# A change to a kernel

A Trainium2 kernel in Tile. Each change is traced through the code before it is run; then its result is given, and at the end why.

## The inputs

The reference program's inputs, by name, type and shape:

~~~text
x: float32 [8, 256, 512]
ctx_2048: float32 [8, 256, 512]
L0_xattn_Wq: float32 [512, 512]
L0_xattn_Wk: float32 [128, 512]
L0_xattn_Wv: float32 [128, 512]
L0_xattn_Wfc: float32 [512, 512]
L0_xattn_bfc: float32 [512]
L0_ffn_gate_w: float32 [32, 512]
L0_ffn_Wg: float32 [32, 512, 192]
L0_ffn_Wu: float32 [32, 512, 192]
L0_ffn_Wd: float32 [32, 192, 512]
L0_ffn_cWg: float32 [16, 512, 128]
L0_ffn_cWu: float32 [16, 512, 128]
L0_ffn_cWd: float32 [16, 128, 512]
~~~

## The kernel

This version passes the check below. Parts that the changes do not touch are left out, as marked.

~~~python
from functools import partial
from contextlib import ExitStack, nullcontext
import concourse.bass as bass
import concourse.tile as tile
from concourse import mybir
from concourse.ap import dram_disjoint_views
from concourse.masks import make_identity
from concourse._compat import with_exitstack
F32 = mybir.dt.float32
I32 = mybir.dt.int32
U32 = mybir.dt.uint32
AF = mybir.ActivationFunctionType
ALU = mybir.AluOpType
AX = mybir.AxisListType
P = 128
B, S, E = 8, 256, 512
HEADS, GROUPS, HD = 32, 8, 16
NT = B * S // P
KC = E // P
NE, NCH, TOPK = 32, 16, 4
SMALL_SCALE = 0.05
LN_EPS = 1e-5
AHEAD, AHEAD_OF = 2, B - 2
CAPS = [352] + [320] * 3 + [304] * 4 + [288] * 4 + [272] * 5 + [256] * 2 + [240] * 6
CAPS += [224] * 3 + [208, 192, 160, 128]
RANKS = [len(CAPS) - 1, len(CAPS) - 2] + list(range(len(CAPS) - 2))
SHARES = [CAPS[r] for r in RANKS]
NS = (max(CAPS) + P - 1) // P
HALF, QUARTER = P // 2, P // 4
WARM = 24
MAXT = B * S
NO_ONE = NS * P
class InOrder:
    def __init__(self, tc, engine):
        self.tc, self.engine, self.last = tc, engine, None
    def __getattr__(self, name):
        instruction = getattr(self.engine, name)
        def issue(*args, **kwargs):
            this = instruction(*args, **kwargs)
            if self.last is not None:
                self.tc.add_manual_dep(
                    this.ins, self.last.ins.name,
                    mybir.DependencyInfo(mybir.DependencyClass.NoSync, mybir.DependencyReason.SCHED_ONLY),
                    reason="its slot comes later",
                )
            self.last = this
            return this
        return issue
@with_exitstack
def xattn_moe(ctx: ExitStack, tc, x, ctxT, wqT, wkT, wvT, wfcT, bfc, gateT, wx, ws, out):
    nc = tc.nc
    pe, dve, act = (InOrder(tc, e) for e in (nc.tensor, nc.vector, nc.scalar))
    const = ctx.enter_context(tc.tile_pool(name="const", bufs=1))
    small = ctx.enter_context(tc.tile_pool(name="small", bufs=4))
    xn_all = nc.dram_tensor("xn_all", (B * S + NO_ONE, E), F32, kind="Internal").ap()
    lists = nc.dram_tensor("lists", (NE * MAXT, 2), F32, kind="Internal").ap()
    tbl_i = nc.dram_tensor("tbl_i", (P, 2), I32, kind="Internal").ap()
    tbl_f = nc.dram_tensor("tbl_f", (P, 1), F32, kind="Internal").ap()
    list_views = dram_disjoint_views(lists, NT * TOPK)
    ident = const.tile([P, P], F32, tag="ident", name="ident")
    make_identity(nc, ident)
    ones = const.tile([P, P], F32, tag="ones", name="ones")
    dve.memset(ones, 1.0)
    taken = const.tile([P, NE], F32, tag="taken", name="taken")
    dve.memset(taken, 0.0)
    block = const.tile([P, 2], F32, tag="block", name="block")
    free = const.tile([P, 2], F32, tag="free", name="free")
# ... lines 68 to 71 left out
    mhalf = const.tile([P, 1], F32, tag="mhalf", name="mhalf")
    nc.gpsimd.memset(mhalf, -0.5)
    gate_sb = const.tile([P, KC, NE], F32, tag="gate", name="gate_sb")
    fills = []
    def counting(name, n, step, per_partition, base=0):
        i = const.tile([P, n], I32, tag=f"{name}_i", name=f"{name}_i")
        nc.gpsimd.iota(i, [[step, n]], base=base, channel_multiplier=per_partition)
        f = const.tile([P, n], F32, tag=f"{name}_f", name=f"{name}_f")
        fills.append(lambda: dve.tensor_copy(f, i))
        return i, f
    token_i = const.tile([P, NT], I32, tag="token", name="token_i")
    nc.gpsimd.iota(token_i, [[P, NT]], base=NO_ONE, channel_multiplier=1)
    _, part_f = counting("part", 1, 0, 1)
    _, col_f = counting("col", P, 1, 0)
    iota_e = col_f[:, :NE]
    _, base_f = counting("base", NE, MAXT, 0)
    _, edge_f = counting("edge", MAXT // P, P, 0)
    earlier = const.tile([P, P], F32, tag="earlier", name="earlier")
    fills.append(lambda: dve.tensor_scalar(earlier, col_f, part_f, None, ALU.is_gt))
    nothing = const.tile([P, E], F32, tag="nothing", name="nothing")
    ys = ctx.enter_context(tc.tile_pool(name="ys", bufs=1))
    ls = ctx.enter_context(tc.tile_pool(name="ls", bufs=6))
    no_one = const.tile([NE, NO_ONE, 2], F32, tag="no_one", name="no_one")
    caps = const.tile([P, NE], F32, tag="caps", name="caps")
    units = [
        [const.tile([P, NS * P], F32, tag=f"{n}{i}", name=f"{n}{i}") for n in "atb"]
        for i in range(2)
    ]
    def fill():
        for f in fills:
            f()
        for i in range(NE):
            if i == 0 or CAPS[i] != CAPS[i - 1]:
                nc.gpsimd.memset(caps[:, i:], float(CAPS[i]))
        for u in units[0] + units[1]:
            nc.gpsimd.memset(u, 0.0)
    def fill_blanks():
        dve.memset(nothing, 0.0)
        dve.memset(no_one, 0.0)
        nc.gpsimd.iota(
            no_one[:, :, 0].bitcast(I32), [[1, NO_ONE]], base=0, channel_multiplier=0
        )
    with ExitStack() as att:
        a6 = att.enter_context(tc.tile_pool(name="a6", bufs=6))
        aq = att.enter_context(tc.tile_pool(name="aq", bufs=3))
        a2 = att.enter_context(tc.tile_pool(name="a2", bufs=2))
        a3 = att.enter_context(tc.tile_pool(name="a3", bufs=3))
        aw = att.enter_context(tc.tile_pool(name="aw", bufs=1))
        bw = att.enter_context(tc.tile_pool(name="bw", bufs=1))
        b3 = att.enter_context(tc.tile_pool(name="b3", bufs=3))
        b2 = att.enter_context(tc.tile_pool(name="b2", bufs=2))
        ax = att.enter_context(tc.tile_pool(name="ax", bufs=8))
        ps_s = att.enter_context(tc.tile_pool(name="ps_s", bufs=1, space=bass.MemoryType.PSUM))
        ps_t = att.enter_context(tc.tile_pool(name="ps_t", bufs=1, space=bass.MemoryType.PSUM))
        ps_m = att.enter_context(tc.tile_pool(name="ps_m", bufs=4, space=bass.MemoryType.PSUM))
        acc = {}
        def statistics(src, n):
            st = small.tile([P, 6], F32, tag="st", name=f"st{n}")
            latest["seen"] = dve.bn_stats(st, src)
            mv = small.tile([P, 2], F32, tag="mv", name=f"mv{n}")
            dve.bn_aggr(mv, st)
            ve = small.tile([P, 1], F32, tag="ve", name=f"ve{n}")
            dve.tensor_scalar(ve, mv[:, 1:2], LN_EPS, None, ALU.add)
            rstd = small.tile([P, 1], F32, tag="rstd", name=f"rstd{n}")
            latest["rstd"] = nc.gpsimd.tensor_tensor(rstd, ve, mhalf, ALU.pow)
            return mv, rstd
        def scaled(dst, src, of):
            mv, rstd = of
            latest["scaled"] = dve.tensor_scalar(
                dst, src, mv[:, 0:1], rstd, ALU.subtract, ALU.mult
            )
        later = []
        def hold(load):
            if passed:
                tc.add_manual_dep(
                    load.ins, passed[-1].ins.name,
                    mybir.DependencyInfo(mybir.DependencyClass.Sync, mybir.DependencyReason.DATA),
                    reason="earlier loads go first",
                )
        passed, latest = [], {}
        def load_x(b):
            for t in (2 * b, 2 * b + 1):
                acc[t] = ax.tile([P, E], F32, tag="acc", name=f"acc{t}")
                hold(nc.sync.dma_start(out=acc[t], in_=x[t * P : (t + 1) * P, :]))
        def load_ctx(b, queue=nc.sync):
            t = b3.tile([P, KC, S], F32, tag="ctx", name=f"ctx_{b}")
            latest["load"] = queue.dma_start(
                out=t, in_=ctxT[b].rearrange("p (kc n) -> p kc n", kc=KC)
            )
            return t
        wq_sb = bw.tile([P, KC, E], F32, tag="wq", name="wq_sb")
        wk_sb = bw.tile([P, KC, P], F32, tag="wk", name="wk_sb")
        wv_sb = bw.tile([P, KC, P], F32, tag="wv", name="wv_sb")
        wfc_sb = aw.tile([P, KC, E], F32, tag="wfc", name="wfc_sb")
        bfc_sb = aw.tile([P, E], F32, tag="bfc", name="bfc_sb")
        for t, queue in ((0, nc.sync), (1, nc.scalar)):
            acc[t] = ax.tile([P, E], F32, tag="acc", name=f"acc{t}")
# ... lines 169 to 172 left out
        with tc.issue_after(latest["load"].ins):
            act.activation(small.tile([P, 1], F32, tag="warm", name="warm"), ones[:, :1], AF.Exp)
        pm = ps_m.tile([P, KC, P], F32, tag="pm", name="pm_warm")
        for i in range(WARM):
            pe.transpose(pm[:, i % KC, :], ident, ident)
        mixers = [aw.tile([P, 2, GROUPS, 32], F32, tag=f"va{i}", name=f"va{i}") for i in range(3)]
        def clear_values():
            clear = nc.gpsimd.memset(mixers[0], 0.0)
            tc.add_manual_dep(
# ... lines 182 to 207 left out
        def norm(t):
            xns[t] = b2.tile([P, E], F32, tag=f"xn{t % 2}", name=f"xn_{t}")
            of = statistics(acc[t], f"a{t}")
            def scale():
                scaled(xns[t], acc[t], of)
                nc.gpsimd.tensor_tensor(acc[t], acc[t], bfc_sb, ALU.add)
            later.append(scale)
        def project(b):
            xT = b2.tile([P, KC, S], F32, tag="xT", name=f"xT_{b}")
            qT = [aq.tile([P, KC, S], F32, tag=f"qT{r}", name=f"qT_{b}_{r}") for r in range(2)]
            kT = a2.tile([P, 2, S], F32, tag="kT", name=f"kT_{b}")
            k1 = b3.tile([P, 2, S], F32, tag="k1", name=f"k1_{b}")
# ... lines 220 to 222 left out
            def turn_x(i):
                t = 2 * b + i
                pm = ps_m.tile([P, KC, P], F32, tag="pm", name=f"pmx_{t}")
                for c in range(KC):
                    pe.transpose(pm[:, c, :], xns[t][:, c * P : (c + 1) * P], ident)
                (dve.tensor_copy if t == 1 else act.copy)(xT[:, :, i * P : (i + 1) * P], pm)
            def keys():
                pm = ps_m.tile([P, S], F32, tag="pm", name=f"pmk_{b}")
# ... lines 231 to 238 left out
                def bare():
                    for r in range(2):
                        act.activation(kT[:, r, :], pm, AF.Copy, scale=block[:, r : r + 1])
                def with_ones():
                    act.activation(
                        k1[:, 0, :], pm, AF.Identity, scale=block[:, 0:1], bias=free[:, 0:1]
                    )
                    dve.tensor_scalar(
                        k1[:, 1, :], pm, block[:, 1:2], free[:, 1:2], ALU.mult, ALU.add
                    )
# ... lines 249 to 253 left out
            def values():
                pm = ps_m.tile([P, 2, P], F32, tag="pm", name=f"pmv_{b}")
                for i in range(2):
                    for kc in range(KC):
                        pe.matmul(
                            pm[:, i, :],
                            lhsT=c_sb[:, kc, i * P : (i + 1) * P],
                            rhs=wv_sb[:, kc, :],
                            start=(kc == 0),
                            stop=(kc == KC - 1),
                        )
                act.copy(v[:, :, :, :HD], pm.rearrange("p i (g d) -> p i g d", d=HD))
            def queries(c):
                pm = ps_m.tile([P, S], F32, tag="pm", name=f"pmq_{b}_{c}")
                for kc in range(KC):
                    pe.matmul(
                        pm,
                        lhsT=wq_sb[:, kc, c * P : (c + 1) * P],
                        rhs=xT[:, kc, :],
                        start=(kc == 0),
                        stop=(kc == KC - 1),
                    )
                for r in range(2):
                    act.activation(qT[r][:, c, :], pm, AF.Copy, scale=1.0 / HD**0.5)
# ... lines 278 to 283 left out
        def scores(k, i):
# ... lines 285 to 287 left out
            if i == 0:
                maxima[k] = a2.tile([P, 2, 2, 2, 4], F32, tag="mx", name=f"mx_{k}")
            home = ps_t if 8 * k + i < LAG and i % 2 else ps_s
            sc = home.tile([P, 2, 2, S], F32, tag="st" if home is ps_t else "sc", name=f"sc_{k}_{i}")
# ... lines 292 to 305 left out
        def shift(k):
# ... lines 307 to 309 left out
            pm = ps_m.tile([16, 2, P], F32, tag="pm", name=f"pmn_{k}")
# ... lines 311 to 314 left out
            mT = a2.tile([16, S], F32, tag="mT", name=f"mT_{k}")
# ... lines 316 to 322 left out
        weights = {}
        def soft(k, i):
# ... lines 325 to 327 left out
            pT = a6.tile([P, 2, 2 * S], F32, tag="pT", name=f"pT_{k}_{i}")
            weights[k, r, kh, hf] = pT
            home = ps_s if 8 * k + i + LAG >= 16 * B and i % 2 else ps_t
            st = home.tile([P, 2, 2 * S], F32, tag="sc" if home is ps_s else "st", name=f"st_{k}_{i}")
# ... lines 332 to 342 left out
        def mix(k, r):
            b, c = divmod(k, 2)
            v = ready[b][3]
            po = ps_m.tile([P, 2 * S], F32, tag="pm", name=f"po_{k}_{r}")
# ... lines 347 to 355 left out
            os = a2.tile([P, 2, S], F32, tag="os", name=f"os_{k}_{r}")
            act.copy(os.rearrange("p j q -> p (j q)"), po)
            mixed[k, r] = os
        def unturn(k, r):
            b, c = divmod(k, 2)
            os = mixed.pop((k, r))
            if (c, r) == (0, 0):
                mixed[b] = a2.tile([P, 2, 2, 2, 2, 4, HD], F32, tag="o", name=f"o_{b}")
            pm = ps_m.tile([P, 2, 2, 4, 32], F32, tag="pm", name=f"pmu_{k}_{r}")
# ... lines 365 to 371 left out
            rr = small.tile([P, 2, 8], F32, tag="rr", name=f"rr_{k}_{r}")
# ... lines 373 to 381 left out
        def finish(t):
            o = mixed[t // 2][:, t % 2].rearrange("p c r j g d -> p (c r j g d)")
            box = {"o": o}
            def turn():
                pm = ps_m.tile([P, KC, P], F32, tag="pm", name=f"pmo_{t}")
                for c in range(KC):
                    pe.transpose(pm[:, c, :], box["o"][:, c * P : (c + 1) * P], ident)
                oT = a2.tile([P, KC, P], F32, tag="oT", name=f"oT_{t}")
                act.copy(oT, pm)
                box["oT"] = oT
            def fc(h):
                half = slice(h * (E // 2), (h + 1) * (E // 2))
                pm = ps_m.tile([P, E // 2], F32, tag="pm", name=f"pmf_{t}_{h}")
# ... lines 395 to 405 left out
                row = box["row"] = a3.tile([P, E], F32, tag="row", name=f"row_{t}")
                def stats():
                    of = statistics(acc[t], f"f{t}")
                    act.dma_start(out=out[NO_ONE + t * P :][:P], in_=acc[t])
                    def scale():
                        scaled(row, acc[t], of)
                        later.append(
                            lambda: act.dma_start(out=xn_all[NO_ONE + t * P :][:P], in_=row)
                        )
                    later.append(scale)
                later.append(stats)
            def turn_h():
                pm = ps_m.tile([P, KC, P], F32, tag="pm", name=f"pmh_{t}")
                for c in range(KC):
                    pe.transpose(pm[:, c, :], box["row"][:, c * P : (c + 1) * P], ident)
                hT = a2.tile([P, KC, P], F32, tag="hT", name=f"hT_{t}")
                act.copy(hT, pm)
                box["hT"] = hT
            def route():
                pm = ps_m.tile([P, NE], F32, tag="pm", name=f"pmr_{t}")
# ... lines 426 to 433 left out
                lg = small.tile([P, NE], F32, tag="lg", name=f"lg_{t}")
                dve.tensor_copy(lg, pm)
                top = small.tile([P, 8], F32, tag="top", name=f"top_{t}")
                dve.max(top, lg)
                which = small.tile([P, 8], U32, tag="which", name=f"which_{t}")
                dve.max_index(which, top, lg)
                nmx = small.tile([P, 1], F32, tag="nmx", name=f"nmx_{t}")
                dve.tensor_scalar(nmx, top[:, 0:1], -1.0, None, ALU.mult)
                ex = small.tile([P, TOPK], F32, tag="ex", name=f"ex_{t}")
                wsum = small.tile([P, 1], F32, tag="wsum", name=f"wsum_{t}")
# ... lines 444 to 448 left out
                e4 = small.tile([P, TOPK], F32, tag="e4", name=f"e4_{t}")
                dve.tensor_copy(e4, which[:, :TOPK])
                hot = small.tile([P, TOPK, NE], F32, tag="hot", name=f"hot_{t}")
# ... lines 452 to 457 left out
                sel = small.tile([P, NE], F32, tag="sel", name=f"sel_{t}")
                dve.tensor_reduce(sel, hot.rearrange("p k e -> p e k"), AX.X, ALU.add)
                box.update(hot=hot, sel=sel, ex=ex, wsum=wsum)
            def place():
                hot, sel, ex = box["hot"], box["sel"], box["ex"]
                pm = ps_m.tile([P, NE], F32, tag="pm", name=f"pmp_{t}")
                pe.matmul(pm, lhsT=ones, rhs=taken, start=True, stop=False)
                pe.matmul(pm, lhsT=earlier, rhs=sel, start=False, stop=True)
                place = small.tile([P, NE], F32, tag="place", name=f"place_{t}")
                dve.tensor_tensor(place, pm, base_f, ALU.add)
                dve.tensor_tensor(taken, taken, sel, ALU.add)
                ent = small.tile([P, TOPK, 2], F32, tag="ent", name=f"ent_{t}")
# ... lines 470 to 472 left out
                rw = small.tile([P, 1], F32, tag="rw", name=f"rw_{t}")
# ... lines 474 to 478 left out
                slot = small.tile([P, TOPK], F32, tag="slot", name=f"slot_{t}")
                dve.tensor_reduce(slot, hot, AX.X, ALU.add)
                slot_i = small.tile([P, TOPK], I32, tag="slot_i", name=f"slot_i_{t}")
# ... lines 482 to 493 left out
        def ranked(name, took=None):
            pm = ps_m.tile([NE, 1], F32, tag="pm", name=f"pm_{name}")
# ... lines 496 to 498 left out
            pr = ps_m.tile([NE, NE], F32, tag="pm", name=f"pm_{name}s")
# ... lines 500 to 502 left out
            count = const.tile([NE, 1], F32, tag=name, name=name)
            dve.tensor_copy(count, pm)
            key = const.tile([NE, 1], F32, tag="key", name=f"key_{name}")
# ... lines 506 to 508 left out
            more = const.tile([NE, NE], F32, tag="more", name=f"more_{name}")
# ... lines 510 to 513 left out
            def rest():
                rank = const.tile([NE, 1], F32, tag="rank", name=f"rank_{name}")
                dve.tensor_reduce(rank, more, AX.X, ALU.add)
                at_rank = const.tile([NE, NE], F32, tag="at_rank", name=f"at_rank_{name}")
                dve.tensor_scalar(at_rank, iota_e[:NE], rank, None, ALU.is_equal)
                return count, rank, at_rank
            return rest
        first_ones = {}
        def count_ahead():
            first_ones["ranks"] = ranked("so_far")
        def rank_ahead():
            count, rank, at_rank = first_ones["ranks"]()
            done = const.tile([NE, 1], F32, tag="done", name="done_ahead")
            dve.tensor_scalar(done, rank, float(AHEAD), None, ALU.is_lt)
            dve.scalar_tensor_tensor(done, count, float(S), done, ALU.min, ALU.mult)
            took = const.tile([NE, NE], F32, tag="took", name="took")
            dve.tensor_scalar(took, ident[:NE, :NE], done, -1.0, ALU.mult, ALU.mult)
            first_ones.update(at_rank=at_rank, done=done, took=took)
        def choose_ahead():
            pm = ps_m.tile([1, NE], F32, tag="pm", name="pm_ahead")
            pe.matmul(pm, lhsT=part_f[:NE], rhs=first_ones["at_rank"], start=True, stop=True)
            order = const.tile([1, AHEAD], I32, tag="order_ahead", name="order_ahead")
            dve.tensor_copy(order, pm[:, :AHEAD])
            first_ones["order"] = order
        def fetch_ahead():
# ... lines 539 to 544 left out
            for n, e in enumerate(experts):
                li = const.tile([P, S // P, 2], F32, tag=f"li_ahead{n}", name=f"li_ahead{n}")
# ... lines 547 to 551 left out
            for n, e in enumerate(experts):
                def load(tile, source, lo, hi):
                    nc.sync.dma_start(
                        out=tile[:, : hi - lo],
                        in_=source[bass.ds(e, 1), :, lo:hi].rearrange("o p n -> (o p) n"),
                    )
                    return tile
                def flat(pool, tag, size, of):
                    return pool.tile([P, size], F32, tag=tag, name=f"{of}_ahead{n}")
# ... lines 561 to 580 left out
                us = [us[:, kc * 2 * P : (kc + 1) * 2 * P] for kc in range(KC)]
                first_ones["weights", n] = up, us, wa, wt, wb
        def gather_ahead():
            for n in range(AHEAD):
                rows = [b2.tile([P, E], F32, tag=f"xn{j}", name=f"ahead{n}_{j}") for j in range(2)]
                for j in range(2):
                    nc.gpsimd.indirect_dma_start(
                        out=rows[j],
                        out_offset=None,
                        in_=xn_all[: NO_ONE + AHEAD_OF * S],
                        in_offset=bass.IndirectOffsetOnAxis(
                            ap=first_ones["li", n][:, j, 0:1].bitcast(I32), axis=0
                        ),
                    )
                first_ones["rows", n] = rows
        def ahead(n):
            a, at, b = units[n]
            up, us, wa, wt, wb = first_ones["weights", n]
            rows, li = first_ones["rows", n], first_ones["li", n]
            half = KC // 2
            xT = [ax.tile([P, half, S], F32, tag="acc", name=f"xT_ahead{n}_0")]
            xT.append(
                nothing.rearrange("p (c n) -> p c n", c=half) if n
                else ax.tile([P, half, S], F32, tag="acc", name=f"xT_ahead{n}_1")
            )
            sums = {}
            steps = {}
            def turn(kc):
                pm = ps_m.tile([P, S], F32, tag="pm", name=f"pmt_ahead{n}_{kc}")
                for j in range(2):
                    pe.transpose(
                        pm[:, j * P : (j + 1) * P], rows[j][:, kc * P : (kc + 1) * P], ident
                    )
                dst = xT[kc // half][:, kc % half, :]
                if n or kc % 2:
                    act.copy(dst, pm)
                else:
                    dve.tensor_copy(dst, pm)
            def sum_of(name):
                if n:
                    return ps_m.tile([P, S], F32, tag="pm", name=f"pm_ahead{n}_{name}")
                if name in ("g", "us"):
                    pool, tag = (ps_s, "sc") if name == "g" else (ps_t, "st")
                    sums["home"] = pool.tile([P, 4, S], F32, tag=tag, name=f"home_{name}")
                return sums["home"][:, {"g": 0, "u": 1, "ug": 2, "gs": 3, "us": 0}[name], :]
            def product(name, cols):
                sums[name] = sum_of(name)
                for kc in range(KC):
                    pe.matmul(
                        sums[name], lhsT=cols[kc], rhs=xT[kc // half][:, kc % half, :],
                        start=(kc == 0), stop=(kc == KC - 1),
                    )
            def gated():
                sg = b3.tile([P, 2, S], F32, tag="k1", name=f"sg_ahead{n}")
                act.activation(sg[:, 0, :], sums["g"], AF.Silu)
                dve.tensor_tensor(a[:, :S], sg[:, 0, :], sums["u"], ALU.mult)
                steps["sg"] = sg
            def gated_tail():
                st = steps["sg"][:HALF, 1, :]
                act.activation(st, sums["ug"][HALF:], AF.Silu)
                for j in range(2):
                    tok = slice(j * P, (j + 1) * P)
                    dve.tensor_tensor(
                        at[j * HALF : (j + 1) * HALF, tok], st[:, tok], sums["ug"][:HALF, tok],
                        ALU.mult,
                    )
            def gated_small():
                ss = steps["sg"][:, 0, :]
                act.activation(ss, sums["gs"], AF.Silu)
                dve.scalar_tensor_tensor(
                    b[:, :S], ss, SMALL_SCALE, sums["us"], ALU.mult, ALU.mult
                )
            def second():
                toks = [slice(j * P, (j + 1) * P) for j in range(2)]
                py = [ps_m.tile([P, E], F32, tag="pm", name=f"py_ahead{n}_{j}") for j in range(2)]
# ... lines 656 to 663 left out
                for j in range(2):
                    y = ys.tile([P, E], F32, tag=f"y{n}{j}", name=f"y_ahead{n}_{j}")
# ... lines 666 to 678 left out
        LAG = 10
# ... lines 680 to 726 left out
        def put_off():
            now = later[:]
            later.clear()
            for step in now:
                step()
# ... lines 732 to 773 left out
        for s in range(16 * B + LAG + 6):
# ... lines 775 to 786 left out
            if s in idle:
                pm = ps_m.tile([P, KC, P], F32, tag="pm", name=f"idle_{s}")
                for c in range(idle[s]):
                    pe.transpose(pm[:, c % KC, :], ident, ident)
            if s == 18:
# ... lines 792 to 799 left out
                hold(nc.sync.dma_start(
                    out=xn_all[:NO_ONE, :].rearrange("(j p) r -> p j r", p=P),
                    in_=nothing.unsqueeze(1).to_broadcast([P, NS, E]),
                ))
# ... lines 804 to 811 left out
        def ending(i, name):
            last[i][name]()
            put_off()
            put_off()
# ... lines 816 to 833 left out
        count, _, at_rank = ranked("count", first_ones["took"])()
        early[0]["gs"]()
        pm = ps_m.tile([1, NE], F32, tag="pm", name="pm_order")
        pe.matmul(pm, lhsT=part_f[:NE], rhs=at_rank, start=True, stop=True)
        pr = ps_m.tile([1, NE], F32, tag="pm", name="pm_begin")
        pe.matmul(pr, lhsT=first_ones["done"], rhs=at_rank, start=True, stop=True)
        order = const.tile([1, NE], I32, tag="order", name="order")
        dve.tensor_copy(order, pm)
        begin_f = const.tile([1, NE], F32, tag="begin_f", name="begin_f")
        dve.tensor_copy(begin_f, pr)
        dve.scalar_tensor_tensor(begin_f, pm, float(MAXT), begin_f, ALU.mult, ALU.add)
        begin = const.tile([1, NE], I32, tag="begin", name="begin")
# ... lines 846 to 860 left out
    wts = ctx.enter_context(tc.tile_pool(name="wts", bufs=4, reuse_waits="tile"))
    m1 = ctx.enter_context(tc.tile_pool(name="m1", bufs=1, reuse_waits="tile"))
    m2 = ctx.enter_context(tc.tile_pool(name="m2", bufs=2, reuse_waits="tile"))
    m3 = ctx.enter_context(tc.tile_pool(name="m3", bufs=3, reuse_waits="tile"))
    m6 = ctx.enter_context(tc.tile_pool(name="m6", bufs=6, reuse_waits="tile"))
    ps_x = ctx.enter_context(tc.tile_pool(name="ps_x", bufs=2, reuse_waits="tile", space=bass.MemoryType.PSUM))
    ps_u = ctx.enter_context(tc.tile_pool(name="ps_u", bufs=3, reuse_waits="tile", space=bass.MemoryType.PSUM))
    ps_y = ctx.enter_context(tc.tile_pool(name="ps_y", bufs=3, reuse_waits="tile", space=bass.MemoryType.PSUM))
    def weights_of(e_r, n, after=None):
        wm = wts.tile([P, 5 * E], F32, tag="wm", name=f"wm_{n}")
        load = nc.sync.dma_start(out=wm, in_=wx[bass.ds(e_r, 1), :, :].rearrange("o p n -> (o p) n"))
        if after is not None:
            tc.add_manual_dep(
                load.ins, after.ins.name,
                mybir.DependencyInfo(mybir.DependencyClass.Sync, mybir.DependencyReason.DATA),
                reason="the rows before go first",
            )
        sm = wts.tile([P, 3 * E], F32, tag="sm", name=f"sm_{n}")
        loads.append(nc.sync.dma_start(out=sm, in_=ws[bass.ds(e_r, 1), :, :].rearrange("o p n -> (o p) n")))
        return wm, sm
    def list_of(entries, n, ns, few=False):
        li = ls.tile([P, NS + 1, 2], F32, tag="li", name=f"li_{n}")
        held["lists", n] = nc.sync.dma_start(
            out=li[:, :ns, :], in_=entries.rearrange("(j p) c -> p j c", p=P)
        )
        if few:
            nc.sync.dma_start(out=li[HALF:, NS, :], in_=entries[(ns - 1) * P :][:HALF])
        return li
    gathers = {}
    def tokens_of(li, n, ns):
        rows = m3.tile([P, NS, E], F32, tag="rows", name=f"rows_{n}")
        for j in range(ns):
            gathers[n] = nc.gpsimd.indirect_dma_start(
                out=rows[:, j, :],
                out_offset=None,
                in_=xn_all,
                in_offset=bass.IndirectOffsetOnAxis(ap=li[:, j, 0:1].bitcast(I32), axis=0),
            )
        return rows
    def tiles_of(w):
        sizes = [min(P, w - i) for i in range(0, w, P)]
        lots = [
            "" if m > HALF or len(sizes) == 1 else "few" if m > QUARTER else "very few"
            for m in sizes
        ]
        full = lots.count("")
        for j in range(full - full % 2):
            lots[j] = "second" if j % 2 else "first"
        return list(zip(sizes, lots))
    def turned(n, rows, ns):
        xT = m2.tile([P, KC, NS * P], F32, tag="xT", name=f"exT_{n}")
        def chunk(kc):
            pt = ps_x.tile([P, NS * P], F32, tag="pt", name=f"ept_{n}_{kc}")
            for j in range(ns):
                tensor.transpose(
                    pt[:, j * P : (j + 1) * P], rows[:, j, kc * P : (kc + 1) * P], ident
                )
            if kc % 2:
                nc.scalar.copy(xT[:, kc, : ns * P], pt[:, : ns * P])
            else:
                nc.vector.tensor_copy(xT[:, kc, : ns * P], pt[:, : ns * P])
        return xT, chunk
    def inner(n, xT, wm, sm, acts, w, between=lambda kc: None):
        a, at, b = acts
        up = wm[:, : 3 * E].rearrange("p (kc n) -> p kc n", kc=KC)
        us = sm[:, : 2 * E].rearrange("p (kc n) -> p kc n", kc=KC)
        def product(cols, name):
            pu = ps_u.tile([P, NS * P], F32, tag="pu", name=f"pu_{n}_{name}")
            for kc in range(KC):
                tensor.matmul(
                    pu[:, :w], lhsT=cols(kc), rhs=xT[:, kc, :w],
                    start=(kc == 0), stop=(kc == KC - 1),
                )
            return pu
        g = product(lambda kc: up[:, kc, 0:P], "g")
        sg = m3.tile([P, NS * P], F32, tag="sg", name=f"sg_{n}")
        nc.scalar.activation(sg[:, :w], g[:, :w], AF.Silu)
        between(0)
        u = product(lambda kc: up[:, kc, P : 2 * P], "u")
        nc.vector.tensor_tensor(a[:, :w], sg[:, :w], u[:, :w], ALU.mult)
        between(1)
        ug = product(lambda kc: up[:, kc, 2 * P : 3 * P], "ug")
        st = m3.tile([HALF, NS * P], F32, tag="st", name=f"st_{n}")
        nc.scalar.activation(st[:, :w], ug[HALF:, :w], AF.Silu)
        for j, (m, lot) in enumerate(tiles_of(w)):
            tok = slice(j * P, j * P + m)
            half = slice(HALF, P) if lot == "second" else slice(0, HALF)
            nc.vector.tensor_tensor(at[half, tok], st[:, tok], ug[:HALF, tok], ALU.mult)
        between(2)
        g = product(lambda kc: us[:, kc, 0:P], "gs")
        sg = m3.tile([P, NS * P], F32, tag="sg", name=f"ss_{n}")
        nc.scalar.activation(sg[:, :w], g[:, :w], AF.Silu)
        between(3)
        u = product(lambda kc: us[:, kc, P : 2 * P], "us")
        nc.vector.scalar_tensor_tensor(
            b[:, :w], sg[:, :w], SMALL_SCALE, u[:, :w], ALU.mult, ALU.mult
        )
    def down(n, acts, wm, sm, li, weight, w):
# ... lines 959 to 961 left out
        py = {}
        tiles = tiles_of(w)
        def evict(j):
            m, lot = tiles[j]
            y = m6.tile([P, E], F32, tag="y", name=f"y_{n}_{j}")
            if lot == "few":
                y2 = m2.tile([HALF, E], F32, tag="y2", name=f"y2_{n}_{j}")
# ... lines 969 to 974 left out
            elif lot == "very few":
                y2 = m2.tile([QUARTER, E], F32, tag="y2", name=f"y2_{n}_{j}")
# ... lines 977 to 995 left out
        for j, (m, lot) in enumerate(tiles):
            tok = slice(j * P, (j + 1) * P)
            py[j] = ps_y.tile([P, E], F32, tag="py", name=f"py_{n}_{j}")
# ... lines 999 to 1032 left out
    def beyond():
        ps = m1.tile([NE, NE], F32, tag="tmp", name="tmp")
        nc.vector.tensor_tensor(ps, at_rank, caps[:NE], ALU.mult)
        has = m1.tile([NE, 4], F32, tag="has", name="has")
# ... lines 1037 to 1041 left out
        over = m1.tile([NE, 1], F32, tag="over", name="over")
        nc.vector.tensor_tensor(over, has[:, 1:2], has[:, 2:3], ALU.subtract)
        steps = MAXT // P
        edge = m1.tile([NE, steps], F32, tag="edge", name="edge")
        nc.vector.tensor_scalar(edge, edge_f[:NE], over, None, ALU.is_lt)
        extra = m1.tile([NE, 1], F32, tag="extra", name="extra")
        nc.vector.tensor_reduce(extra, edge, AX.X, ALU.add)
        pm = ps_x.tile([NE, 1], F32, tag="pt", name="pm_first")
        nc.tensor.matmul(pm, lhsT=earlier[:NE, :NE], rhs=extra, start=True, stop=True)
        nc.vector.tensor_copy(has[:, 3:4], pm)
        ends_at = m1.tile([NE, 1], F32, tag="ends_at", name="ends_at")
        nc.vector.tensor_tensor(ends_at, has[:, 3:4], extra, ALU.add)
        pm = ps_x.tile([P, 1], F32, tag="pt", name="pm_total")
        nc.tensor.matmul(pm, lhsT=ones[:NE], rhs=extra, start=True, stop=True)
        total = m1.tile([P, 1], I32, tag="total", name="total")
        nc.vector.tensor_copy(total, pm)
        whose = m1.tile([NE, P], F32, tag="whose", name="whose")
# ... lines 1059 to 1062 left out
        pm = ps_x.tile([P, 4], F32, tag="pt", name="pm_whose")
        nc.tensor.matmul(pm, lhsT=whose, rhs=has, start=True, stop=True)
        of = m1.tile([P, 4], F32, tag="of", name="of")
        nc.vector.tensor_copy(of, pm)
        lo = m1.tile([P, 2], F32, tag="lo", name="lo")
# ... lines 1068 to 1074 left out
        ended = m1.tile([P, 1], F32, tag="ended", name="ended")
        nc.vector.tensor_tensor(ended, lo[:, 0:1], lo[:, 1:2], ALU.subtract)
        pair_i = m1.tile([P, 2], I32, tag="pair_i", name="pair_i")
# ... lines 1078 to 1084 left out
        line = m1.tile([1, P, 2], I32, tag="line", name="line")
        nc.sync.dma_start(out=line, in_=tbl_i.rearrange("(o n) c -> o n c", o=1))
        return total, line
    ns_of = [(c + P - 1) // P for c in SHARES]
    held = {}
    loads = []
    def numbers(i):
        with tc.issue_after(loads[-1].ins) if i > 2 else nullcontext():
            held["expert", i] = nc.sync.value_load(
                order[0:1, RANKS[i] : RANKS[i] + 1], min_val=0, max_val=NE - 1
            )
            held["row", i] = nc.sync.value_load(
                begin[0:1, RANKS[i] : RANKS[i] + 1], min_val=0, max_val=NE * MAXT - NS * P
            )
    def fetch_list(i):
        if i < NE:
            if i > 2:
                numbers(i)
            held["list", i] = list_of(
                lists[bass.ds(held["row", i], ns_of[i] * P), :], i, ns_of[i],
                tiles_of(SHARES[i])[-1][1] == "few",
            )
    def fetch_weights(i):
        if i < NE:
            held["weights", i] = weights_of(held["expert", i], i, gathers[1] if i == 2 else None)
    def fetch_tokens(i):
        if i < NE:
            held["tokens", i] = tokens_of(held["list", i], i, ns_of[i])
    before = []
    def in_turn(stores):
        for j, s in enumerate(stores):
            for t in stores[:j]:
                tc.declare_no_dep(s.ins, t.ins, reason="different tokens")
            for t in before:
                tc.add_manual_dep(
                    s.ins, t.ins.name,
                    mybir.DependencyInfo(mybir.DependencyClass.Sync, mybir.DependencyReason.DATA),
                    reason="the same tokens",
                )
        before[:] = stores
    def behind(instruction):
        return tc.issue_after(instruction.ins)
# ... lines 1127 to 1142 left out
    fetch_tokens(0)
    with behind(held["lists", 2]):
        fetch_weights(0)
    fetch_weights(1)
    fetch_tokens(1)
    fetch_weights(2)
    fetch_list(3)
    tensor = pe
    now = turned(0, held["tokens", 0], ns_of[0])
    for kc in range(KC):
        now[1](kc)
    with behind(gathers[1]):
        add_ahead(0)
    with behind(before[-1]):
# ... lines 1157 to 1161 left out
    for i in range(NE):
# ... lines 1163 to 1166 left out
        wm, sm = held["weights", i]
        acts = units[i % 2]
        tensor = nc.tensor if i else pe
        if i + 1 < NE:
            then = turned(i + 1, held["tokens", i + 1], ns_of[i + 1])
            inner(i, now[0], wm, sm, acts, SHARES[i], then[1])
        else:
            inner(i, now[0], wm, sm, acts, SHARES[i])
        now = then
        li = held["list", i]
# ... lines 1177 to 1182 left out
    with tc.For_i(0, n_extra, 1) as i:
        at = line.rearrange("o n c -> o (n c)")
        e_r = nc.sync.value_load(at[:, bass.ds(i * 2, 1)], min_val=0, max_val=NE - 1)
        row_r = nc.sync.value_load(
            at[:, bass.ds(i * 2 + 1, 1)], min_val=0, max_val=NE * MAXT - P
        )
        li = list_of(lists[bass.ds(row_r, P), :], "l", 1)
        wm, sm = weights_of(e_r, "l")
        rows = tokens_of(li, "l", 1)
        ed = m1.tile([P, 1], F32, tag="led", name="led")
        nc.sync.dma_start(out=ed, in_=tbl_f[bass.ds(i, 1), :].to_broadcast([P, 1]))
        weight = m1.tile([P, 1], F32, tag="weight", name="weight")
        nc.vector.scalar_tensor_tensor(
            weight, part_f, ed, li[:, 0, 1:2], ALU.is_ge, ALU.mult
        )
        xT, chunk = turned("l", rows, 1)
        for kc in range(KC):
            chunk(kc)
        inner("l", xT, wm, sm, units[0], P)
        last = down("l", units[0], wm, sm, li, lambda j: weight, P)
        for t in before:
            tc.add_manual_dep(
# ... lines 1205 to 1208 left out
def kernel(**inputs):
    import numpy as np
    import concourse.bacc as bacc
    from concourse.bass_utils import run_bass_kernel_spmd
    def turned(a):
        return np.ascontiguousarray(np.asarray(a).T)
    def heads(a, *order):
        a = a.reshape(E, 4, 2, 2, 2, HD)
        return np.ascontiguousarray(a.transpose(order).reshape(E, E))
    def rows_first(a):
        n, _, w = a.shape
        return a.reshape(n, KC, P, w).transpose(0, 2, 1, 3)
    def chunks(a):
        flat = rows_first(a.reshape(-1, E, a.shape[-1]))
        return np.ascontiguousarray(flat.reshape(*a.shape[:-2], P, -1))
    def first_layer(*blocks):
        return rows_first(np.concatenate(blocks, axis=2)).reshape(NE, P, -1)
# ... lines 1226 to 1230 left out
    given = {
# ... lines 1232 to 1242 left out
        "wx": np.ascontiguousarray(
            np.concatenate([large, d[:, :P], np.tile(d[:, P:], (1, 2, 1))], axis=2)
# ... lines 1245 to 1249 left out
    for name, a in given.items():
        arrays[f"in_{name}_dram"] = a
        args.append(
            nc.dram_tensor(
# ... lines 1254 to 1256 left out
    args.append(nc.dram_tensor("out_dram", (B * S + NO_ONE, E), F32, kind="ExternalOutput").ap())
# ... lines 1258 to 1262 left out
~~~

## The check

Each version is built for the chip and then run in the instruction-level simulator with its race detector on. The run must end, and the outputs must be finite and agree with the reference within bounds. A version can fail by a data race, a semaphore race, a deadlock, NaN or inf, wrong values, a read of memory that it has not written, or a refusal by the build. The simulator fills memory that was never written with NaN and refuses most reads of bytes that still belong to an earlier tile. Tile gives a tile its slot at its first write; tiles of one tag take their slots in the order in which the code first writes them, while other ready work may be reordered; a deadlock over slots is found when the kernel is built.

## Change 1, to the kernel above

~~~diff
--- before.py
+++ after.py
@@ -9,6 +9,7 @@
 F32 = mybir.dt.float32
 I32 = mybir.dt.int32
 U32 = mybir.dt.uint32
+U16 = mybir.dt.uint16
 AF = mybir.ActivationFunctionType
 ALU = mybir.AluOpType
 AX = mybir.AxisListType
@@ -30,6 +31,10 @@
 WARM = 24
 MAXT = B * S
 NO_ONE = NS * P
+def halves_of(a):
+    return a.bitcast(U16).rearrange("p (n two) -> p two n", two=2)
+def joined(copy, dst, turned, kc):
+    copy(halves_of(dst), turned.rearrange("p (two c) n -> p c two n", two=2)[:, kc])
 class InOrder:
     def __init__(self, tc, engine):
         self.tc, self.engine, self.last = tc, engine, None
@@ -52,7 +57,7 @@
     pe, dve, act = (InOrder(tc, e) for e in (nc.tensor, nc.vector, nc.scalar))
     const = ctx.enter_context(tc.tile_pool(name="const", bufs=1))
     small = ctx.enter_context(tc.tile_pool(name="small", bufs=4))
-    xn_all = nc.dram_tensor("xn_all", (B * S + NO_ONE, E), F32, kind="Internal").ap()
+    xn_all = nc.dram_tensor("xn_all", (B * S + NO_ONE, 2 * E), U16, kind="Internal").ap()
     lists = nc.dram_tensor("lists", (NE * MAXT, 2), F32, kind="Internal").ap()
     tbl_i = nc.dram_tensor("tbl_i", (P, 2), I32, kind="Internal").ap()
     tbl_f = nc.dram_tensor("tbl_f", (P, 1), F32, kind="Internal").ap()
@@ -115,7 +120,7 @@
         a6 = att.enter_context(tc.tile_pool(name="a6", bufs=6))
         aq = att.enter_context(tc.tile_pool(name="aq", bufs=3))
         a2 = att.enter_context(tc.tile_pool(name="a2", bufs=2))
-        a3 = att.enter_context(tc.tile_pool(name="a3", bufs=3))
+        a3 = att.enter_context(tc.tile_pool(name="a3", bufs=2))
         aw = att.enter_context(tc.tile_pool(name="aw", bufs=1))
         bw = att.enter_context(tc.tile_pool(name="bw", bufs=1))
         b3 = att.enter_context(tc.tile_pool(name="b3", bufs=3))
@@ -409,9 +414,13 @@
                     act.dma_start(out=out[NO_ONE + t * P :][:P], in_=acc[t])
                     def scale():
                         scaled(row, acc[t], of)
-                        later.append(
-                            lambda: act.dma_start(out=xn_all[NO_ONE + t * P :][:P], in_=row)
-                        )
+                        def split():
+                            halves = a3.tile([P, 2 * E], U16, tag="halves", name=f"split_{t}", bufs=1)
+                            act.copy(
+                                halves.rearrange("p (two n) -> p two n", two=2), halves_of(row)
+                            )
+                            act.dma_start(out=xn_all[NO_ONE + t * P :][:P], in_=halves)
+                        later.append(split)
                     later.append(scale)
                 later.append(stats)
             def turn_h():
@@ -582,7 +591,9 @@
                 first_ones["weights", n] = up, us, wa, wt, wb
         def gather_ahead():
             for n in range(AHEAD):
-                rows = [b2.tile([P, E], F32, tag=f"xn{j}", name=f"ahead{n}_{j}") for j in range(2)]
+                rows = [
+                    b2.tile([P, 2 * E], U16, tag=f"xn{j}", name=f"ahead{n}_{j}") for j in range(2)
+                ]
                 for j in range(2):
                     nc.gpsimd.indirect_dma_start(
                         out=rows[j],
@@ -592,11 +603,17 @@
                             ap=first_ones["li", n][:, j, 0:1].bitcast(I32), axis=0
                         ),
                     )
-                first_ones["rows", n] = rows
+                turned = first_ones["turned", n] = aq.tile(
+                    [P, 2 * KC, S], U16, tag=f"qT{n}", name=f"turned_ahead{n}"
+                )
+                for j in range(2):
+                    nc.sync.dma_start(
+                        out=turned[:, :, j * P : (j + 1) * P], in_=rows[j], transpose=True
+                    )
         def ahead(n):
             a, at, b = units[n]
             up, us, wa, wt, wb = first_ones["weights", n]
-            rows, li = first_ones["rows", n], first_ones["li", n]
+            halves, li = first_ones["turned", n], first_ones["li", n]
             half = KC // 2
             xT = [ax.tile([P, half, S], F32, tag="acc", name=f"xT_ahead{n}_0")]
             xT.append(
@@ -606,16 +623,8 @@
             sums = {}
             steps = {}
             def turn(kc):
-                pm = ps_m.tile([P, S], F32, tag="pm", name=f"pmt_ahead{n}_{kc}")
-                for j in range(2):
-                    pe.transpose(
-                        pm[:, j * P : (j + 1) * P], rows[j][:, kc * P : (kc + 1) * P], ident
-                    )
-                dst = xT[kc // half][:, kc % half, :]
-                if n or kc % 2:
-                    act.copy(dst, pm)
-                else:
-                    dve.tensor_copy(dst, pm)
+                copy = act.copy if n or kc % 2 else dve.tensor_copy
+                joined(copy, xT[kc // half][:, kc % half, :], halves, kc)
             def sum_of(name):
                 if n:
                     return ps_m.tile([P, S], F32, tag="pm", name=f"pm_ahead{n}_{name}")
@@ -799,7 +808,7 @@
                 ))
                 hold(nc.sync.dma_start(
                     out=xn_all[:NO_ONE, :].rearrange("(j p) r -> p j r", p=P),
-                    in_=nothing.unsqueeze(1).to_broadcast([P, NS, E]),
+                    in_=nothing.bitcast(U16).unsqueeze(1).to_broadcast([P, NS, 2 * E]),
                 ))
             if s in do_ahead:
                 do_ahead[s]()
@@ -861,20 +870,15 @@
     wts = ctx.enter_context(tc.tile_pool(name="wts", bufs=4, reuse_waits="tile"))
     m1 = ctx.enter_context(tc.tile_pool(name="m1", bufs=1, reuse_waits="tile"))
     m2 = ctx.enter_context(tc.tile_pool(name="m2", bufs=2, reuse_waits="tile"))
+    mh = ctx.enter_context(tc.tile_pool(name="mh", bufs=2, reuse_waits="tile"))
     m3 = ctx.enter_context(tc.tile_pool(name="m3", bufs=3, reuse_waits="tile"))
     m6 = ctx.enter_context(tc.tile_pool(name="m6", bufs=6, reuse_waits="tile"))
-    ps_x = ctx.enter_context(tc.tile_pool(name="ps_x", bufs=2, reuse_waits="tile", space=bass.MemoryType.PSUM))
+    ps_x = ctx.enter_context(tc.tile_pool(name="ps_x", bufs=1, reuse_waits="tile", space=bass.MemoryType.PSUM))
     ps_u = ctx.enter_context(tc.tile_pool(name="ps_u", bufs=3, reuse_waits="tile", space=bass.MemoryType.PSUM))
-    ps_y = ctx.enter_context(tc.tile_pool(name="ps_y", bufs=3, reuse_waits="tile", space=bass.MemoryType.PSUM))
-    def weights_of(e_r, n, after=None):
+    ps_y = ctx.enter_context(tc.tile_pool(name="ps_y", bufs=4, reuse_waits="tile", space=bass.MemoryType.PSUM))
+    def weights_of(e_r, n):
         wm = wts.tile([P, 5 * E], F32, tag="wm", name=f"wm_{n}")
-        load = nc.sync.dma_start(out=wm, in_=wx[bass.ds(e_r, 1), :, :].rearrange("o p n -> (o p) n"))
-        if after is not None:
-            tc.add_manual_dep(
-                load.ins, after.ins.name,
-                mybir.DependencyInfo(mybir.DependencyClass.Sync, mybir.DependencyReason.DATA),
-                reason="the rows before go first",
-            )
+        nc.sync.dma_start(out=wm, in_=wx[bass.ds(e_r, 1), :, :].rearrange("o p n -> (o p) n"))
         sm = wts.tile([P, 3 * E], F32, tag="sm", name=f"sm_{n}")
         loads.append(nc.sync.dma_start(out=sm, in_=ws[bass.ds(e_r, 1), :, :].rearrange("o p n -> (o p) n")))
         return wm, sm
@@ -887,16 +891,23 @@
             nc.sync.dma_start(out=li[HALF:, NS, :], in_=entries[(ns - 1) * P :][:HALF])
         return li
     gathers = {}
-    def tokens_of(li, n, ns):
-        rows = m3.tile([P, NS, E], F32, tag="rows", name=f"rows_{n}")
-        for j in range(ns):
+    def tokens_of(li, n, w):
+        rows = mh.tile([P, NS, 2 * E], U16, tag="rows", name=f"rows_{n}")
+        for j, (m, _) in enumerate(tiles_of(w)):
             gathers[n] = nc.gpsimd.indirect_dma_start(
-                out=rows[:, j, :],
+                out=rows[:m, j, :],
                 out_offset=None,
                 in_=xn_all,
-                in_offset=bass.IndirectOffsetOnAxis(ap=li[:, j, 0:1].bitcast(I32), axis=0),
+                in_offset=bass.IndirectOffsetOnAxis(ap=li[:m, j, 0:1].bitcast(I32), axis=0),
             )
         return rows
+    def turn_halves(rows, n, w):
+        halves = mh.tile([P, 2 * KC, NS * P], U16, tag="halves", name=f"halves_{n}")
+        for j, (m, _) in enumerate(tiles_of(w)):
+            nc.sync.dma_start(
+                out=halves[:, :, j * P : j * P + m], in_=rows[:m, j, :], transpose=True
+            )
+        return halves
     def tiles_of(w):
         sizes = [min(P, w - i) for i in range(0, w, P)]
         lots = [
@@ -907,18 +918,11 @@
         for j in range(full - full % 2):
             lots[j] = "second" if j % 2 else "first"
         return list(zip(sizes, lots))
-    def turned(n, rows, ns):
+    def turned(n, halves, w):
         xT = m2.tile([P, KC, NS * P], F32, tag="xT", name=f"exT_{n}")
         def chunk(kc):
-            pt = ps_x.tile([P, NS * P], F32, tag="pt", name=f"ept_{n}_{kc}")
-            for j in range(ns):
-                tensor.transpose(
-                    pt[:, j * P : (j + 1) * P], rows[:, j, kc * P : (kc + 1) * P], ident
-                )
-            if kc % 2:
-                nc.scalar.copy(xT[:, kc, : ns * P], pt[:, : ns * P])
-            else:
-                nc.vector.tensor_copy(xT[:, kc, : ns * P], pt[:, : ns * P])
+            copy = nc.scalar.copy if kc % 2 else nc.vector.tensor_copy
+            joined(copy, xT[:, kc, :w], halves[:, :, :w], kc)
         return xT, chunk
     def inner(n, xT, wm, sm, acts, w, between=lambda kc: None):
         a, at, b = acts
@@ -1106,10 +1110,13 @@
             )
     def fetch_weights(i):
         if i < NE:
-            held["weights", i] = weights_of(held["expert", i], i, gathers[1] if i == 2 else None)
+            held["weights", i] = weights_of(held["expert", i], i)
     def fetch_tokens(i):
         if i < NE:
-            held["tokens", i] = tokens_of(held["list", i], i, ns_of[i])
+            held["tokens", i] = tokens_of(held["list", i], i, SHARES[i])
+    def turn_tokens(i):
+        if i < NE:
+            held["halves", i] = turn_halves(held["tokens", i], i, SHARES[i])
     before = []
     def in_turn(stores):
         for j, s in enumerate(stores):
@@ -1143,12 +1150,14 @@
     fetch_tokens(0)
     with behind(held["lists", 2]):
         fetch_weights(0)
+    turn_tokens(0)
     fetch_weights(1)
     fetch_tokens(1)
+    turn_tokens(1)
     fetch_weights(2)
     fetch_list(3)
     tensor = pe
-    now = turned(0, held["tokens", 0], ns_of[0])
+    now = turned(0, held["halves", 0], SHARES[0])
     for kc in range(KC):
         now[1](kc)
     with behind(gathers[1]):
@@ -1164,11 +1173,12 @@
             fetch_tokens(i + 3)
         fetch_weights(i + 3)
         fetch_list(i + 4)
+        turn_tokens(i + 2)
         wm, sm = held["weights", i]
         acts = units[i % 2]
         tensor = nc.tensor if i else pe
         if i + 1 < NE:
-            then = turned(i + 1, held["tokens", i + 1], ns_of[i + 1])
+            then = turned(i + 1, held["halves", i + 1], SHARES[i + 1])
             inner(i, now[0], wm, sm, acts, SHARES[i], then[1])
         else:
             inner(i, now[0], wm, sm, acts, SHARES[i])
@@ -1188,14 +1198,14 @@
         )
         li = list_of(lists[bass.ds(row_r, P), :], "l", 1)
         wm, sm = weights_of(e_r, "l")
-        rows = tokens_of(li, "l", 1)
+        rows = tokens_of(li, "l", P)
         ed = m1.tile([P, 1], F32, tag="led", name="led")
         nc.sync.dma_start(out=ed, in_=tbl_f[bass.ds(i, 1), :].to_broadcast([P, 1]))
         weight = m1.tile([P, 1], F32, tag="weight", name="weight")
         nc.vector.scalar_tensor_tensor(
             weight, part_f, ed, li[:, 0, 1:2], ALU.is_ge, ALU.mult
         )
-        xT, chunk = turned("l", rows, 1)
+        xT, chunk = turned("l", turn_halves(rows, "l", P), P)
         for kc in range(KC):
             chunk(kc)
         inner("l", xT, wm, sm, units[0], P)
~~~

### Trace

**Step 1. The hunks in order.**
- `U16`, `halves_of` and `joined` are new: a strided uint16 view of fp32 data, and a copy into it.
- `xn_all` becomes (B*S+384) x 1024 uint16, 2048 bytes a row as before.
- `a3` goes from 3 buffers to 2. The new tag `halves` has `bufs=1`, and a deferred `split` writes it on ACT and stores it.
- `gather_ahead`: rows are uint16 in tags `xn0`/`xn1`, and `turned` in tag `qT{n}` is filled by DMA transposes from SP.
- `ahead`: `turn` copies from `turned`, and its PSUM tile goes.
- The blank rows store `nothing` bitcast to uint16.
- Pools: `mh` is new with 2 buffers; `ps_x` 2 to 1; `ps_y` 3 to 4. `weights_of` loses its manual dependency.
- `tokens_of`, `turn_halves` and `turned` take a width. The loop adds `turn_tokens(i + 2)`, and the extra loop uses the same path.

**Step 2. Does the bit layout survive the round trip?** `halves_of(row)` views 512 floats as [P, 2, 512], element (two, n) being half `two` of float n. `split` writes that in order, so row columns 0-511 are low halves and 512-1023 high halves. The transpose output is [P, 8, m]; under the block-by-block reading, block c holds columns 128c to 128c+127. `"p (two c) n -> p c two n"` at `kc` picks blocks kc and 4+kc, which are the two halves of feature chunk kc. `halves_of(dst)` has shape [P, 2, m] with step 2, equal to the source shape. The layout is consistent. The block order for this rank of output is the builder's, and the Trainium skill does not say it in that detail.

**Step 3. Are uint16 copies exact?** The Vector and Scalar engines compute in fp32, and values stop at 65535, below 2^24. No float NaN pattern is interpreted, because each half is an integer. ACT uses Copy, whose segment is an identity. All operands lie in SBUF, so the narrow-write rule for PSUM does not apply. Exact.

**Step 4. Do the transposes meet the hardware rules?** The Trainium skill's DMA page asks for HWDGE issue, an SBUF destination, a 2-byte dtype, a partition count in multiples of 16 and 32-byte alignment. They are issued by `nc.sync`. Last-tile sizes from `CAPS` are 352:96, 320:64, 304:48, 288:32, 272:16, 256:128, 240:112, 224:96, 208:80, 192:64, 160:32, 128:128. Every one is a multiple of 16. Destination blocks start at j*256 bytes and rows step by 768 bytes (512 in the ahead path), both multiples of 32. Source blocks start at j*2048 bytes. The partition moves only in dim 0.

**Step 5. Can two transposing streams meet?** The same page warns that transposes from different streams in flight together corrupt silently. Every printed transpose DMA is on `nc.sync`; gathers on `nc.gpsimd` carry no transpose. There is one stream, so that hazard is absent.

**Step 6. Is `xn_all` written in time?** The old chain was stats, scale, then a deferred store. The new one is stats, scale, then a deferred `split` that copies and stores. Both take three `put_off` rounds, so the store is traced in the same round, before the same readers. Its input `row` is written by `scaled`. The blank rows have shape [P, 3, 1024] uint16 on both sides. Tile tracks DRAM write to gather as before.

**Step 7. Can `row` with two slots, or `halves` with one, lock up?** Row t is freed by `turn_h(t)` and by `split`. Row t+2 belongs to the next batch, 16 steps later by `16 * B`. For tokens 14 and 15 the slots come from 12 and 13. `halves` for t+1 waits on the store for t, which for its data waits only on its own copy. The step tables (lines 680 to 786) are left out. Nothing printed asks for three live rows.

**Step 8. Ahead tiles.** An `xn` slot stays 2048 bytes. `turned` is 8*256*2 = 4096 bytes, exactly the qT slot of 4*256*4. `turned` waits for the reader of an old qT tile; with three buffers, batches 6 and 7 plus `turned` fit. Lines 561 to 580 of `fetch_ahead`, which choose tags for weights, are left out. Both j writes cover columns 0-255, and gathers fill all 128 partitions of each `rows[j]`, so every read byte is written. For n = 1, part of xT is `nothing`; its store at s == 18 now reads a bitcast of the same tile, so the write-after-read order still applies.

**Step 9. Expert slots, by hand.** Rows 0 and 1 take slots 0 and 1 and are turned before the loop. Rows 2 needs slot 0, freed by `turn_tokens(0)`. Rows 3 needs slot 1, freed by `turn_tokens(1)`; at i=0, halves 2 needs halves 0, read by `now[1](kc)` before the loop. At i=1, rows 4 needs rows 2, turned at i=0; halves 3 needs halves 1, read inside `inner(0)`. At i=15, halves 17 needs halves 15, read inside `inner(14)`. At i=29, halves 31 needs halves 29, read inside `inner(28)`. At i=30, `turn_tokens(32)` returns. Every release comes earlier in code order. The guard around `fetch_tokens(i + 3)` and the call for rows 2 are in left-out lines; no cycle shows.

**Step 10. Does an SP wait close a loop?** A transpose on SP waits for its gather. That gather needs its list, loaded from SP earlier, `xn_all` stores on the ACT queue, and a freed rows slot. For i=0, list 0 is before gather 0. For gather 3 the list is `fetch_list(3)`, ahead of `turn_tokens(2)`. No gather needs a later SP load.

**Step 11. Short widths.** With w=352, tile 2 gathers `rows[:96, 2, :]` and turns 96 columns, ending at 352. `turned` copies `:w`, and `inner` reads `xT[:, kc, :w]`, so columns 352-383 are never read there. `down` may read activations to (j+1)*P, but `units` are cleared whole by `fill`, as before. Index `li[:m]` lies inside the loaded `li[:, :ns]`.

**Step 12. PSUM and SBUF.** Banks: 1+3+4 = 8, each tile at most 2048 bytes. In `beyond`, `pm_first` is copied before `pm_total` is written, and that before `pm_whose`, so one `pt` slot suffices in the printed lines. `mh` holds 2*6144 + 2*6144 = 24576 bytes against 18432 for the former rows, a small growth. `a3` stays at 6144 bytes.

**Step 13. Removed waits.** The dependency of weights 2 on `gathers[1]` guarded no shared bytes, since `wm` and `rows` are different tiles. It only ordered traffic. The removed PE transposes took their PSUM tiles and both evictions with them. In the ahead path no printed use of `first_ones["rows", n]` remains.

**Step 14. The extra loop.** `tokens_of(li, "l", P)` gives one tile of 128; halves and xT cover columns 0-127, and `inner` reads 128. Closed.

**Step 15. Forecast.** No printed line yields a fault. The riskiest access is the transposing DMA `out=halves[:, :, j * P : j * P + m], in_=rows[:m, j, :]`. Its sizes are closed by `CAPS`, and its stream by `nc.sync`. Residual risk lies in the builder's handling of this transpose shape and in the hidden slot schedule. The version is expected to pass.

Verdict before the run: it passes the check (chance of passing: 70 in 100).

### Result

The version passed the check. It also gave the right result on a Trainium2 chip.

## Why change 1 passed

A near version produced NaN or inf:

~~~text
NonfiniteError: halves_0_1026 has 112 nan elements, 0.1708984375%
~~~

From that version to this one (the hunks that bear on the fault; 3 others are left out):

~~~diff
--- before.py
+++ after.py
@@ -58,5 +58,5 @@
     const = ctx.enter_context(tc.tile_pool(name="const", bufs=1))
     small = ctx.enter_context(tc.tile_pool(name="small", bufs=4))
-    xn_all = nc.dram_tensor("xn_all", (B * S + NO_ONE, E), F32, kind="Internal").ap()
+    xn_all = nc.dram_tensor("xn_all", (B * S + NO_ONE, 2 * E), U16, kind="Internal").ap()
     lists = nc.dram_tensor("lists", (NE * MAXT, 2), F32, kind="Internal").ap()
     tbl_i = nc.dram_tensor("tbl_i", (P, 2), I32, kind="Internal").ap()
@@ -416,8 +416,7 @@
                         scaled(row, acc[t], of)
                         def split():
-                            halves = a3.tile([P, E], F32, tag="halves", name=f"halves_{t}", bufs=1)
+                            halves = a3.tile([P, 2 * E], U16, tag="halves", name=f"split_{t}", bufs=1)
                             act.copy(
-                                halves.bitcast(U16).rearrange("p (two n) -> p two n", two=2),
-                                halves_of(row),
+                                halves.rearrange("p (two n) -> p two n", two=2), halves_of(row)
                             )
                             act.dma_start(out=xn_all[NO_ONE + t * P :][:P], in_=halves)
@@ -593,5 +592,7 @@
         def gather_ahead():
             for n in range(AHEAD):
-                rows = [b2.tile([P, E], F32, tag=f"xn{j}", name=f"ahead{n}_{j}") for j in range(2)]
+                rows = [
+                    b2.tile([P, 2 * E], U16, tag=f"xn{j}", name=f"ahead{n}_{j}") for j in range(2)
+                ]
                 for j in range(2):
                     nc.gpsimd.indirect_dma_start(
@@ -892,5 +893,5 @@
     gathers = {}
     def tokens_of(li, n, w):
-        rows = mh.tile([P, NS, E], F32, tag="rows", name=f"rows_{n}")
+        rows = mh.tile([P, NS, 2 * E], U16, tag="rows", name=f"rows_{n}")
         for j, (m, _) in enumerate(tiles_of(w)):
             gathers[n] = nc.gpsimd.indirect_dma_start(
~~~

The easiest place to break is the tile that holds the packed halves. `halves_of(row)` puts the low 16 bits of neighbouring floats side by side. Read as fp32, such a word takes its exponent from mantissa bits, so finite data can show a NaN pattern. The near version declared that tile `[P, E], F32` under `name=f"halves_{t}"` and wrote it through a bitcast.

Its message counts 112 NaN elements as 0.1708984375%, which gives 65536 elements, or 128 x 512. That is the fp32 split tile for t = 0. An expert's `halves` tile would have 128 x 8 x 384 = 393216. Columns 0 to 255 of the fp32 view hold the low halves, 32768 words. If those bits are about uniform, one in 256 has an all-ones exponent, about 128 and near 112.

The passing version allocates `[P, 2 * E], U16`, and `xn_all` and both kinds of gathered rows are uint16 too, so no packed word is typed as a float on the way. The deciding rule is that the simulator tests most operands that an instruction or a DMA reads, in the dtype of the view through which each is read. In the near version the store `act.dma_start(out=xn_all[NO_ONE + t * P :][:P], in_=halves)` reads the tile with no bitcast, so as fp32. The bytes are the same in both versions, so harm on a chip from the near version is unlikely; not run.

The trace in hindsight. The forecast was right. Step 3 comes nearest to the deciding point: "No float NaN pattern is interpreted, because each half is an integer". It argued this for the copies alone and did not follow the dtype in which the store, the gathers and the transposes read the packed words. Step 10 is incomplete: it places the `xn_all` stores on the ACT queue, while the blank rows are stored by `nc.sync` at `s == 18`, which is earlier and closes no loop. The result settles the block order left open in step 2, and the transpose shape left open in step 15. It also settles the slot questions of steps 7, 8 and 9, which rested partly on left-out lines. It shows that whatever `down` reads in step 11 does no harm, but not how far it reads."}

To carry over. When a change packs pieces of floats into new words, follow the dtype of the view through which each instruction or DMA reads them (the declared dtype where there is no bitcast), because this checker tests a read through a float view for NaN even where only integers were meant.
